# A change to a kernel

A Trainium2 kernel in raw Bass. Each change is traced through the code before it is run; then its result is given, and at the end why.

## The inputs

From the reference program:

~~~python
kernel_name = 'mk_flamingo_gated_d1_seqx_r8_a8e2fe'
~~~

The reference program's inputs, by name, type and shape:

~~~text
x: float32 [4, 256, 256]
ctx_2048: float32 [4, 256, 256]
g_xattn: float32 [1]
g_ffn: float32 [1]
L0_xattn_ln_w: float32 [256]
L0_xattn_ln_b: float32 [256]
L0_xattn_wq: float32 [2048, 256]
L0_xattn_wq_scale: float32 []
L0_xattn_q_in_scale: float32 [256]
L0_xattn_wqx: float32 [2048, 256]
L0_xattn_wqx_scale: float32 []
L0_xattn_qx_in_scale: float32 [256]
L0_xattn_wk: float32 [1024, 256]
L0_xattn_wk_scale: float32 []
L0_xattn_k_in_scale: float32 [256]
L0_xattn_wv: float32 [1024, 256]
L0_xattn_wv_scale: float32 []
L0_xattn_v_in_scale: float32 [256]
L0_xattn_w_kv_x: float32 [2048, 256]
L0_xattn_qln_w: float32 [128]
L0_xattn_qln_b: float32 [128]
L0_xattn_kln_w: float32 [128]
L0_xattn_kln_b: float32 [128]
L0_xattn_qxln_w: float32 [128]
L0_xattn_qxln_b: float32 [128]
L0_xattn_kxln_w: float32 [128]
L0_xattn_kxln_b: float32 [128]
L0_xattn_wproj: float32 [256, 4096]
L0_xattn_proj_w_scale: float32 []
L0_xattn_proj_in_scale: float32 []
L0_xattn_proj_smooth: float32 [4096]
L0_ffn_gate_w: float32 [64, 256]
L0_ffn_gate_up_proj: float32 [64, 256, 192]
L0_ffn_down_proj: float32 [64, 96, 256]
L0_ffn_shared_gate_w: float32 [192, 256]
L0_ffn_shared_up_w: float32 [192, 256]
L0_ffn_shared_down_w: float32 [256, 192]
~~~

## The kernel

This version passes the check below. Parts that the changes do not touch are left out, as marked.

~~~python
import concourse.bass as bass
from concourse import mybir
from contextlib import ExitStack
def flamingo_kernel(nc: bass.Bass, t: dict, out: bass.AP):
    F32 = mybir.dt.float32
    F32R = mybir.dt.float32r
    BF16 = mybir.dt.bfloat16
    U16 = mybir.dt.uint16
    ALU = mybir.AluOpType
    ACT = mybir.ActivationFunctionType
    AX = mybir.AxisListType
    P = 128
    NB, SEQ, H = t["x"].shape
    D = t["L0_xattn_qln_w"].shape[0]
    G = t["L0_xattn_wk"].shape[0] // D
    HPG = t["L0_xattn_wq"].shape[0] // D // G
    T = NB * SEQ
    NT = T // P
    TPB = SEQ // P
    HC = H // P
    NTYPE = 2
    EPS = 1e-5
    E, _, I2 = t["L0_ffn_gate_up_proj"].shape
    I = I2 // 2
    SI = t["L0_ffn_shared_gate_w"].shape[0]
    K = 6
    CAP = 64
    NPAIR = E // 2
    RING = 4
    XW = H + E + 2
    FP8_MAX = 448.0
    SM_SCALE = float(D) ** -0.5
    assert (NB, SEQ, H, D, G, HPG) == (4, 256, 256, 128, 8, 2)
    SCALARS = ["L0_xattn_wq_scale", "L0_xattn_wk_scale", "L0_xattn_wv_scale", "L0_xattn_wqx_scale",
# ... lines 35 to 37 left out
    with ctx:
        def sb(name, shape, dt=F32, of=attn_mem):
            return of.enter_context(nc.sbuf_tensor(name, shape, dt))
        def sem(name):
            return ctx.enter_context(nc.semaphore(name))
# ... lines 43 to 58 left out
        LNW, LNB, INS, QW, KW, SMO = 0, 2, 4, 12, 16, 20
# ... lines 60 to 93 left out
        proj_ps = attn_mem.enter_context(nc.psum_tensor("proj_ps", [P, 2, 512], F32))
        s_ps = attn_mem.enter_context(nc.psum_tensor("s_ps", [P, 2, TPB, SEQ], F32))
        pT_ps = attn_mem.enter_context(nc.psum_tensor("pT_ps", [P, 2, TPB, SEQ], F32))
        aux_ps = attn_mem.enter_context(nc.psum_tensor("aux_ps", [P, 2, 512], F32))
        attn_mem.close()
        def sm(name, shape, dt=F32):
            return sb(name, shape, dt, of=ctx)
# ... lines 101 to 137 left out
        rows_dram = nc.dram_tensor("rows_dram", [T + 1, XW], F32, kind="Internal").ap()
        out_ps = ctx.enter_context(nc.psum_tensor("out_ps", [P, NT, H], F32))
        work_ps = ctx.enter_context(nc.psum_tensor("work_ps", [P, 4, 512], F32))
# ... lines 141 to 161 left out
        aux_filled = sem("aux_filled")
# ... lines 163 to 167 left out
        smooth_ready = sem("smooth_ready")
# ... lines 169 to 231 left out
        PRO = (["vec"] + [f"h{i}" for i in range(4)] + [f"ctx{i}" for i in range(4)]
               + [f"w{i}" for i in range(4)] + ["Tq", "Tk", "Tqx"])
        NPRO = len(PRO)
        assert NPRO % 2 == 0
        def fills(first, last):
            names = []
            for b in range(NB + last):
                prev, cur, nxt = not (first and b == 0), b < NB, not (last and b >= NB - 1)
                names += [("PVx", b)] * prev
                names += [("Tq", b), ("Tk", b)] * nxt
                names += [("W0", b), ("W1", b)] * (b == 2 and not last)
                names += [("Tqx", b)] * nxt + [("OP", b)] * prev
                names += [("W2", b), ("W3", b)] * (b == 2 and not last)
                names += [("WP0", b), ("WP1", b)] * (b == 0)
                names += [("PVs", b)] * cur
            return names
        FIRST, MID, LAST = fills(True, False), fills(False, False), fills(False, True)
        assert len(FIRST) % 2 == 0 and len(MID) % 2 == 0
        class Fill:
            def __init__(self, start, half, i):
                self.bank, self.filled, self.free = i % 2, start + (i + 1), half + i // 2
                self.drained = self.free + 1
        def pro_fill(name):
            return Fill(0, 0, PRO.index(name))
        def fill(g, kind, name, b, back=0):
            skipped = len(MID) - len(FIRST)
            if kind == "first":
                if back:
                    return pro_fill(name)
                return Fill(NPRO, NPRO // 2, FIRST.index((name, b)))
            names = LAST if kind == "last" and not back else MID
            return Fill(g * len(MID) + (NPRO - skipped), g * (len(MID) // 2) + (NPRO - skipped) // 2,
                        names.index((name, b)) - back * len(MID))
        def fill_before(g, kind, name, b):
            return fill(g, kind, name, b - 1) if b > 0 else fill(g, kind, name, NB - 1, back=1)
        def wait(eng, s, value):
            if not (isinstance(value, int) and value <= 0):
                eng.wait_ge(s, value)
        def steps(g, kind):
            last = kind == "last"
            for b in range(NB + last):
                yield b, not (kind == "first" and b == 0), b < NB, not (last and b >= NB - 1)
        def pair_slots(it, kind):
            for u in range(RING + (kind == "last")):
                yield (it * RING + u, u % RING, not (kind == "first" and u == 0), u < RING,
                       not (kind == "last" and u >= RING - 1))
        NIT = NPAIR // RING
# ... lines 279 to 283 left out
        def _(sp):
            sp.dma_start(x_sb[:, :, :], t["x"].rearrange("b (n p) h -> p (b n) h", p=P)).then_inc(x_loaded, 16)
            sp.wait_ge(rows_clear, 1)
            for name, row in (("L0_xattn_ln_w", 0), ("L0_xattn_ln_b", 2), ("L0_xattn_q_in_scale", 4),
                              ("L0_xattn_k_in_scale", 6), ("L0_xattn_v_in_scale", 8),
# ... lines 289 to 292 left out
                n = t[name].shape[0] // P
                sp.dma_start(vec_rows[row:row + n, :], t[name].rearrange("(r p) -> r p", p=P)).then_inc(vec_loaded, 16)
            for i, name in enumerate(SCALARS):
                sp.dma_start(scal[:, i:i + 1], t[name].partition_broadcast(P)).then_inc(scal_loaded, 16)
            sp.dma_start(ctx_raw, t["ctx_2048"].rearrange("b (n p) h -> p (b n) h", p=P)).then_inc(ctx_loaded, 16)
            def load_w(g):
                for name, n, at, off in w_srcs:
                    sp.dma_start(w_raw[:, at:at + n, :],
                                 t[name][bass.ds(g * (n * D) + off, n * D), :].rearrange("(r p) h -> p r h", p=P)
                                 ).then_inc(w_loaded, 16)
            def load_wp(g):
                for ty in range(NTYPE):
                    sp.dma_start(wp_raw[:, :, ty, :],
                                 t["L0_xattn_wproj"][:, bass.ds(g * (HPG * D) + ty * G * HPG * D, HPG * D)]
                                 .rearrange("(o p) d -> p o d", p=P)).then_inc(wp_loaded, 16)
            def load_pair(i, u):
                sp.dma_start(w_up[:, u, :, :, :].rearrange("p e c j -> p (e c) j"),
                             t["L0_ffn_gate_up_proj"][bass.ds(i * 2, 2), :, :].rearrange("e (c p) j -> p (e c) j", p=P)
                             ).then_inc(wx_loaded[u], 16)
                sp.dma_start(w_down[:, u, :, :],
                             t["L0_ffn_down_proj"][bass.ds(i * 2, 2), :, :].rearrange("e i h -> i e h")
                             ).then_inc(wx_loaded[u], 16)
            load_w(0)
            load_wp(0)
            sp.dma_start(gate_raw[:, :], t["L0_ffn_gate_w"]).then_inc(raw_loaded, 16)
            for i, name in enumerate(("L0_ffn_shared_gate_w", "L0_ffn_shared_up_w")):
                sp.dma_start(shared_raw[:, 2 * i:2 * i + 2, :], t[name].rearrange("(a p) h -> p a h", a=2)
# ... lines 320 to 322 left out
            for u in range(RING):
                load_pair(u, u)
            sp.wait_ge(aux_filled, PRO.index("w3") + 1)
            load_w(1)
            sp.wait_ge(aux_filled, fill(0, "first", "WP1", 0).filled)
            load_wp(1)
            sp.wait_ge(aux_filled, fill(0, "first", "W3", 2).filled)
            load_w(2)
            with sp.Fori(1, G - 2) as g:
                sp.wait_ge(aux_filled, fill(g, "mid", "WP1", 0).filled)
                load_wp(g + 1)
                sp.wait_ge(aux_filled, fill(g, "mid", "W3", 2).filled)
                load_w(g + 2)
            sp.wait_ge(aux_filled, fill(G - 2, "mid", "WP1", 0).filled)
            load_wp(G - 1)
            sp.wait_ge(f_const_ready, 3)
            sp.dma_start(rows_dram[T:T + 1, :], zero_row[:, :]).then_inc(rows_stored, 16)
            sp.wait_ge(scores_ready, 1)
            sp.dma_start(rows_dram[0:T, :].rearrange("(n p) w -> p n w", p=P), xs[:, :, :]).then_inc(rows_stored, 16)
            with sp.Fori(1, NIT) as it:
                for u in range(RING):
                    sp.wait_ge(down_done, it * RING + (u - RING + 1))
                    load_pair(it * RING + u, u)
            out_v = out.rearrange("b (n p) h -> p (b n) h", p=P)
            for n in range(0, NT, 2):
                sp.wait_ge(x2_ready, n + 2)
                sp.dma_start(out_v[:, n:n + 2, :], x_sb[:, n:n + 2, :]).then_inc(out_stored, 16)
            sp.wait_ge(out_stored, 16 * (NT // 2))
        @block.gpsimd
        def _(pool):
# ... lines 353 to 364 left out
            def link(ins):
                chain[0] += 1
                ins.then_inc(pool_chain, 1)
            def rstd_of(n, i, tt):
                pool.wait_ge(ss_ready, n * 2 + (tt + 1))
                pool.sem_inc(pool_turn, 1)
                nc.gpsimd.tensor_scalar(var6[:, tt, :], ss[:, tt, :], 1.0 / D, EPS, ALU.mult, ALU.add
                                        ).then_inc(pool_chain, 1)
                pool.wait_ge(pool_chain, n * 2 + (tt + 1))
                if not (isinstance(n, int) and n == 0):
                    pool.wait_ge(qk_normed, n * 2 + (tt - 1))
                nc.gpsimd.tensor_tensor(rstd[:, tt, :], var6[:, tt, :], minus_half[:, 0:6], ALU.pow
                                        ).then_inc(rstd_ready, 1)
            def p_norm(m, r):
                pool.wait_ge(rsum_ready, m + 1)
                pool.sem_inc(pool_turn, 1)
                for st in range(TPB):
                    ins = nc.gpsimd.tensor_scalar(p_sb[:, r, st, :], p_sb[:, r, st, :], rsum[:, r, st:st + 1], 1.0,
                                                  ALU.mult, ALU.mult)
                ins.then_inc(p_ready, 1)
            def round_cat(n, par, ty):
                pool.wait_ge(magic_ready, n * 2 + (ty + 1))
                nc.gpsimd.tensor_tensor(z_bf[:, ty, :], yc_bf[:, ty, :], mg_bf[:, ty, :], ALU.add).then_inc(catq_ready, 1)
                pool.wait_ge(catq_ready, n * 4 + (2 * ty + 1))
                nc.gpsimd.tensor_tensor(catq[:, par, ty * HPG:(ty + 1) * HPG, :].rearrange("p a b -> p (a b)"),
                                        z_bf[:, ty, :], mg_bf[:, ty, :], ALU.subtract).then_inc(catq_ready, 1)
            for tt in range(TPB):
                rstd_of(0, 0, tt)
            def body(g, kind):
                for b, prev, cur, nxt in steps(g, kind):
                    n = g * NB + b
                    for k in range(4):
                        m = g * 16 + (4 * b + k)
                        if (prev or k > 0) and (cur or k == 0):
                            p_norm(m - 1, (k - 1) % 4)
                        if nxt and k < 2:
                            rstd_of(n + 1, 0, k)
                        if prev and k == 0:
                            round_cat(n - 1, (b - 1) % 2, 0)
                        if prev and k == 2:
                            round_cat(n - 1, (b - 1) % 2, 1)
            body(0, "first")
            with pool.Fori(1, G - 1) as g:
                body(g, "mid")
# ... lines 409 to 415 left out
            nc.gpsimd.iota(from_end[:, :], pattern=[[-1, T]], base=T, channel_multiplier=0,
                           allow_small_or_imprecise_dtypes=True).then_inc(f_const_ready, 1)
            nc.gpsimd.iota(iota_t[:, :], pattern=[[1, T]], base=0, channel_multiplier=0,
                           allow_small_or_imprecise_dtypes=True).then_inc(f_const_ready, 1)
            pool.wait_ge(f_const_clear, 1)
            nc.gpsimd.affine_select(out=pick[:, :, :], in_=pick[:, :, :], compare_op=ALU.not_equal, fill=1.0,
# ... lines 422 to 424 left out
            pool.wait_ge(rows_stored, 32)
            def gathers(it, first):
                if not first:
                    for u in range(RING):
# ... lines 429 to 446 left out
        def _(act):
            def evac(f, out_, func, **kw):
                return nc.scalar.activation(out_, aux_ps[:, f.bank, :], func, **kw)
            act.wait_ge(vec_ready, 1)
            for i in range(4):
                f = pro_fill(f"h{i}")
                c, half = i // 2, i % 2
                act.wait_ge(aux_filled, f.filled)
                evac(f, yT[:, c, half * 512:(half + 1) * 512], ACT.Identity,
                     scale=vec[:, LNW + c:LNW + c + 1], bias=vec[:, LNB + c:LNB + c + 1]).then_inc(aux_free[f.bank], 1)
# ... lines 457 to 461 left out
            def w_hi(i, f):
                c, x = i // 2, i % 2
                dst = wT[:, 0, c, x * 512:(x + 1) * 512]
                act.wait_ge(aux_filled, f.filled)
                src = aux_ps[:, f.bank, :]
                if x == 0:
                    nc.scalar.activation(dst[:, 0:256], src[:, 0:256], ACT.Copy, scale=wscale[:, 0, c:c + 1])
                    nc.scalar.activation(dst[:, 256:384], src[:, 256:384], ACT.Copy, scale=wscale[:, 1, c:c + 1])
                    nc.scalar.activation(dst[:, 384:512], src[:, 384:512], ACT.Copy, scale=wscale[:, 2, c:c + 1]
                                         ).then_inc(whi_ready, 1)
                else:
                    nc.scalar.activation(dst[:, 0:256], src[:, 0:256], ACT.Copy, scale=wscale[:, 3, c:c + 1])
                    nc.scalar.activation(dst[:, 256:512], src[:, 256:512], ACT.Copy).then_inc(whi_ready, 1)
# ... lines 475 to 477 left out
            def squares(n, b4, tt):
                act.wait_ge(proj_done, n * 2 + (tt + 1))
                wait(act, ss_ready, n * 2 + (tt - 1))
                pv = proj_ps[:, :, :]
                nc.scalar.activation(sq[:, tt, :].rearrange("p (a b) -> p a b", a=2), pv[:, :, 0:3 * D],
                                     ACT.Square).then_inc(sq_ready, 1)
                nc.scalar.activation(v_sb[:, b4, tt, :, :], pv[:, :, 3 * D:4 * D], ACT.Copy).then_inc(v_ready, 1)
            def evac_Tq(n, par, ty, f):
                act.wait_ge(aux_filled, f.filled)
                w = QW + 2 * ty
                nc.scalar.activation(qT[:, par, ty, :, :].rearrange("p a b -> p (a b)"), aux_ps[:, f.bank, :],
                                     ACT.Identity, scale=vec[:, w:w + 1], bias=vec[:, w + 1:w + 2]
                                     ).then_inc(aux_free[f.bank], 1)
            def evac_Tk(n, par, f):
                act.wait_ge(aux_filled, f.filled)
                for ty in range(NTYPE):
                    w = KW + 2 * ty
                    ins = nc.scalar.activation(kT[:, par, ty, :], aux_ps[:, f.bank, ty * SEQ:(ty + 1) * SEQ],
                                               ACT.Identity, scale=vec[:, w:w + 1], bias=vec[:, w + 1:w + 2])
                ins.then_inc(aux_free[f.bank], 1)
# ... lines 498 to 502 left out
            def exps(m, r):
                act.wait_ge(max_ready, m + 1)
                wait(act, pT_filled, m - 3)
                for st in range(TPB):
                    ins = nc.scalar.activation(p_sb[:, r, st, :], s_ps[:, r % 2, st, :], ACT.Exp,
                                               bias=negmax[:, r, st:st + 1],
                                               accum_out=psum_row[:, r, st:st + 1])
                ins.then_inc(exp_done, 1)
            def y_of(n, ty, f):
                act.wait_ge(aux_filled, f.filled)
                wait(act, magic_ready, n * 2 + (ty - 1))
                for h in range(HPG):
                    ins = nc.scalar.activation(y_bf[:, ty, h * SEQ:(h + 1) * SEQ],
                                               aux_ps[:, f.bank, h * SEQ:(h + 1) * SEQ], ACT.Copy,
                                               scale=smooth_g[:, 2 * ty + h:2 * ty + h + 1])
                ins.then_inc(aux_free[f.bank], 1)
            def shared_T(n):
                act.wait_ge(shared_T_filled, n + 1)
                nc.scalar.activation(s_actT[:, n % 2, :, :].rearrange("p a s -> p (a s)"),
                                     work_ps[0:SI // 2, 3, 0:2 * P], ACT.Copy).then_inc(shared_T_ready, 1)
            def body(g, kind):
                for b, prev, cur, nxt in steps(g, kind):
                    n = g * NB + b
                    if prev:
                        act.wait_ge(smooth_ready, g + (1 if b > 0 else 0))
                        y_of(n - 1, 0, fill_before(g, kind, "PVs", b))
                    if cur:
                        exps(g * 16 + 4 * b, 0)
                    if nxt:
                        squares(n + 1, (b + 1) % NB, 0)
                    if cur:
                        exps(g * 16 + (4 * b + 1), 1)
                    if nxt:
                        squares(n + 1, (b + 1) % NB, 1)
                    if prev:
                        y_of(n - 1, 1, fill(g, kind, "PVx", b))
                    if cur:
                        exps(g * 16 + (4 * b + 2), 2)
                    if nxt:
                        evac_Tq(n + 1, (b + 1) % 2, 0, fill(g, kind, "Tq", b))
                        evac_Tk(n + 1, (b + 1) % 2, fill(g, kind, "Tk", b))
                    if b == 2 and kind != "last":
                        w_hi(0, fill(g, kind, "W0", b))
                        w_hi(1, fill(g, kind, "W1", b))
                    if cur:
                        exps(g * 16 + (4 * b + 3), 3)
                    if nxt:
                        evac_Tq(n + 1, (b + 1) % 2, 1, fill(g, kind, "Tqx", b))
                    if b == 2 and kind != "last":
                        w_hi(2, fill(g, kind, "W2", b))
                        w_hi(3, fill(g, kind, "W3", b))
                    if b == 0:
                        for i in range(2):
                            f = fill(g, kind, f"WP{i}", b)
                            act.wait_ge(aux_filled, f.filled)
                            nc.scalar.activation(wpT[:, 0, 2 * i:2 * i + 2, :].rearrange("p a b -> p (a b)"),
                                                 aux_ps[:, f.bank, :], ACT.Copy).then_inc(wphi_ready, 1)
# ... lines 560 to 587 left out
            def eo_hi(i, u):
                act.wait_ge(down_done, i + 1)
                wait(act, combined, i)
                nc.scalar.activation(eo[:, 0, :], work_ps[:, 3, 0:H], ACT.Copy, scale=w_slot[:, u % 2:u % 2 + 1]
                                     ).then_inc(eo_hi_ready, 1)
            def evac_gxT(i, u):
                act.wait_ge(gxT_filled, i + 1)
                wait(act, up_done, i - 1)
                nc.scalar.activation(gxT[:, u % 2, :, :].rearrange("p c s -> p (c s)"), work_ps[:, 0, 0:HC * P],
                                     ACT.Copy).then_inc(gxT_ready, 1)
            def silus(i):
                act.wait_ge(up_done, i + 1)
                nc.scalar.activation(silu_g[:, :], work_ps[:, 1, 0:I], ACT.Silu).then_inc(silu_ready, 1)
# ... lines 601 to 614 left out
        def _(dve):
            chain = [0]
            def link(ins):
                chain[0] += 1
                ins.then_inc(dve_chain, 1)
                dve.wait_ge(dve_chain, chain[0])
# ... lines 621 to 672 left out
            def w_lo(i, f, count):
                c, x = i // 2, i % 2
                hi = wT[:, 0, c, x * 512:(x + 1) * 512].bitcast(F32)
                lo = wT[:, 1, c, x * 512:(x + 1) * 512]
                src = aux_ps[:, f.bank, :]
                dve.wait_ge(whi_ready, count)
                if x == 0:
                    for a, e, ty in ((0, 256, 0), (256, 384, 1), (384, 512, 2)):
                        ins = nc.vector.scalar_tensor_tensor(lo[:, a:e], src[:, a:e], wscale[:, ty, c:c + 1],
                                                             hi[:, a:e], ALU.mult, ALU.subtract)
                else:
                    nc.vector.scalar_tensor_tensor(lo[:, 0:256], src[:, 0:256], wscale[:, 3, c:c + 1],
                                                   hi[:, 0:256], ALU.mult, ALU.subtract)
                    ins = nc.vector.tensor_tensor(lo[:, 256:512], src[:, 256:512], hi[:, 256:512], ALU.subtract)
                ins.then_inc(aux_free[f.bank], 1)
            for i in range(4):
                w_lo(i, pro_fill(f"w{i}"), i + 1)
            def normed(n, tt):
                dve.wait_ge(sq_ready, n * 2 + (tt + 1))
                nc.vector.tensor_reduce(ss[:, tt, :], sq[:, tt, :].rearrange("p (a d) -> p a d", d=D), AX.X, ALU.add
                                        ).then_inc(ss_ready, 1)
            def scaled(n, tt, f):
                dve.wait_ge(rstd_ready, n * 2 + (tt + 1))
                dve.wait_ge(v_ready, n * 2 + (tt + 1))
                if f is not None:
                    dve.wait_ge(aux_filled, f.filled)
                nc.vector.tensor_tensor(
                    qk_tok[:, tt, :].rearrange("p (x a d) -> p x a d", x=2, d=D),
                    proj_ps[:, :, 0:3 * D].rearrange("p x (a d) -> p x a d", d=D),
                    rstd[:, tt, :].rearrange("p (x a) -> p x a", x=2).unsqueeze(3).to_broadcast([P, 2, 3, D]),
                    ALU.mult).then_inc(qk_normed, 1)
# ... lines 704 to 706 left out
            def maxes(m, r):
                dve.wait_ge(s_ready, m + 1)
                nc.vector.tensor_reduce(negmax[:, r, :], s_ps[:, r % 2, :, :], AX.X, ALU.max, negate=True
                                        ).then_inc(max_ready, 1)
            def recip(m, r):
                dve.wait_ge(exp_done, m + 1)
                nc.vector.reciprocal(rsum[:, r, :], psum_row[:, r, :]).then_inc(rsum_ready, 1)
            def evac_pT(m, r, f):
                dve.wait_ge(pT_filled, m + 1)
                if f is not None:
                    dve.wait_ge(aux_filled, f.filled)
                nc.vector.tensor_copy(pT_sb[:, r // 2, r % 2, :, :], pT_ps[:, r % 2, :, :]).then_inc(pT_ready, 1)
            def magic(n, ty, f):
                dve.wait_ge(aux_free[f.bank], f.drained)
                wait(dve, catq_ready, (n - 1) * 4 + 2 * (ty + 1))
                nc.vector.tensor_scalar(yc_bf[:, ty, :], y_bf[:, ty, :], FP8_MAX, -FP8_MAX, ALU.min, ALU.max
                                        ).then_inc(round_chain, 1)
                dve.wait_ge(round_chain, n * 4 + (2 * ty + 1))
                nc.vector.tensor_scalar(ex_bf[:, ty, :].bitcast(U16), yc_bf[:, ty, :].bitcast(U16), 0x7F80, None,
                                        ALU.bitwise_and).then_inc(round_chain, 1)
                dve.wait_ge(round_chain, n * 4 + (2 * ty + 2))
                nc.vector.tensor_scalar(mg_bf[:, ty, :], ex_bf[:, ty, :], 2.0 ** -6, 24.0, ALU.max, ALU.mult
                                        ).then_inc(magic_ready, 1)
            def add_acc(b, f):
                dve.wait_ge(aux_filled, f.filled)
                dst = acc[:, TPB * b:TPB * (b + 1), :].rearrange("p a b -> p (a b)")
                nc.vector.tensor_tensor(dst, aux_ps[:, f.bank, :], dst, ALU.add
                                        ).then_inc(aux_free[f.bank], 1)
            def body(g, kind):
                for b, prev, cur, nxt in steps(g, kind):
                    n = g * NB + b
                    for k in range(4):
                        m = g * 16 + (4 * b + k)
                        if cur:
                            maxes(m, k)
                        if (prev or k > 0) and (cur or k == 0):
                            recip(m - 1, (k - 1) % 4)
                        if nxt and k < 2:
                            normed(n + 1, k)
                        if (prev or k > 1) and (cur or k <= 1):
                            n_used = n - 1 if k < 2 else n
                            f = None
                            if not (isinstance(n_used, int) and n_used == 0):
                                f = fill_before(g, kind, "PVx" if k < 2 else "PVs", b)
                            evac_pT(m - 2, (k - 2) % 4, f)
                        if prev and k == 0:
                            magic(n - 1, 0, fill_before(g, kind, "PVs", b))
                        if nxt and k < 2:
                            f = fill_before(g, kind, "Tqx", b)
                            scaled(n + 1, k, f)
                        if prev and k == 2:
                            magic(n - 1, 1, fill(g, kind, "PVx", b))
                        if b == 0 and k == 2:
                            for ty in range(NTYPE):
                                ins = nc.vector.tensor_copy(smooth_g[:, 2 * ty:2 * ty + 2],
                                                            rvec[:, bass.ds(g * HPG + (SMO + ty * G * HPG), HPG)])
                            ins.then_inc(smooth_ready, 1)
                        if k == 3 and prev:
                            add_acc((b - 1) % NB, fill(g, kind, "OP", b))
                        if b == 2 and kind != "last" and k >= 2:
                            for i in (2 * k - 4, 2 * k - 3):
                                w_lo(i, fill(g, kind, f"W{i}", b), g * 4 + (4 + i + 1))
                        if b == 0 and k == 3:
                            for i in range(2):
                                f = fill(g, kind, f"WP{i}", b)
                                dve.wait_ge(wphi_ready, g * 2 + (i + 1))
                                blk = slice(2 * i, 2 * i + 2)
                                nc.vector.tensor_tensor(wpT[:, 1, blk, :].rearrange("p a b -> p (a b)"),
                                                        aux_ps[:, f.bank, :],
                                                        wpT[:, 0, blk, :].rearrange("p a b -> p (a b)").bitcast(F32),
                                                        ALU.subtract).then_inc(aux_free[f.bank], 1)
# ... lines 778 to 818 left out
            link(ins)
            nc.vector.tensor_scalar(mask[:, :, :], marked[:, :, 0:E], -2.0, None, ALU.is_equal).then_inc(mask_ready, 1)
            def shared_mult(n):
                dve.wait_ge(shared_silu_ready, n + 1)
                wait(dve, shared_T_filled, n - 1)
                nc.vector.tensor_tensor(s_act[:, n % 2, :], work_ps[:, 1 + n % 2, SI:2 * SI], sg_act[:, n % 2, :],
                                        ALU.mult).then_inc(shared_act_ready, 1)
# ... lines 826 to 853 left out
            def eo_lo(i, u):
                dve.wait_ge(eo_hi_ready, i + 1)
                nc.vector.scalar_tensor_tensor(eo[:, 1, :], work_ps[:, 3, 0:H], w_slot[:, u % 2:u % 2 + 1],
                                               eo[:, 0, :].bitcast(F32), ALU.mult, ALU.subtract).then_inc(eo_ready, 1)
            def build_onehot(i, u):
                wait(dve, combined, i - 1)
                nc.vector.tensor_scalar(onehot[:, u % 2, :], iota_t[:, :], tok_slot[:, bass.ds(i, 1)], None,
                                        ALU.is_equal).then_inc(onehot_ready, 1)
            def gated(i):
                dve.wait_ge(silu_ready, i + 1)
                wait(dve, hidT_filled, i)
                nc.vector.tensor_tensor(hid[:, :], work_ps[:, 1, I:2 * I], silu_g[:, :], ALU.mult
                                        ).then_inc(hid_ready, 1)
            def evac_hidT(i):
                dve.wait_ge(hidT_filled, i + 1)
                wait(dve, down_done, i)
                nc.vector.tensor_copy(hidT[:, :], work_ps[0:I, 2, 0:P]).then_inc(hidT_ready, 1)
# ... lines 871 to 889 left out
        def _(pe):
# ... lines 891 to 906 left out
            def fill_w(i, f):
                c, x = i // 2, i % 2
                wait(pe, aux_free[f.bank], f.free)
                for j in range(4):
                    blk = w_raw[:, 4 * x + j, c * P:(c + 1) * P]
                    dst = aux_ps[:, f.bank, j * P:(j + 1) * P]
                    if j < 3:
                        ins = nc.tensor.matmul(dst, blk, center[:, :], start=True, stop=True)
                    else:
                        ins = nc.tensor.transpose(dst, blk, ident[:, :])
                ins.then_inc(aux_filled, 1)
# ... lines 918 to 920 left out
            def project(n, b4, tt):
                wait(pe, qk_normed, n * 2 + tt)
                wait(pe, v_ready, n * 2 + tt)
                tok = slice(b4 * SEQ + tt * P, b4 * SEQ + (tt + 1) * P)
                for ty, bank, at, width in ((0, 0, 0, 256), (1, 0, 256, 128), (2, 0, 384, 128), (3, 1, 0, 256)):
                    dst = proj_ps[:, bank, at:at + width]
                    for c in range(HC):
                        for part in range(2):
                            nc.tensor.matmul(dst, xq[:, ty, c, tok], wT[:, part, c, bank * 512 + at:bank * 512 + at + width],
                                             start=(c == 0 and part == 0), stop=(c == HC - 1 and part == 1))
                terms = [(c, a, w) for c in range(HC) for a, w in ((0, 0), (0, 1), (1, 0))]
                for i, (c, a, w) in enumerate(terms):
                    ins = nc.tensor.matmul(proj_ps[:, 1, 256:512], ctxT[:, a, c, tok], wT[:, w, c, 768:1024],
                                           start=(i == 0), stop=(i == len(terms) - 1))
                ins.then_inc(proj_done, 1)
            def fill_T(which, f):
                pe_free(f)
                at = {"Tq": (0, 1), "Tk": (2, 5), "Tqx": (3, 4)}[which]
                for a, blk in enumerate(at):
                    for tt in range(TPB):
                        ins = nc.tensor.transpose(aux_ps[:, f.bank, a * SEQ + tt * P:a * SEQ + (tt + 1) * P],
                                                  qk_tok[:, tt, blk * D:(blk + 1) * D], ident[:, :])
                ins.then_inc(aux_filled, 1)
            def pe_free(f):
                wait(pe, aux_free[f.bank], f.free)
# ... lines 946 to 952 left out
            for which in ("Tq", "Tk", "Tqx"):
                fill_T(which, pro_fill(which))
            def scores(g, kind, b, k):
                m = g * 16 + (4 * b + k)
                ty, h, par = k // 2, k % 2, b % 2
                wait(pe, exp_done, m - 1)
                for st in range(TPB):
                    ins = nc.tensor.matmul(s_ps[:, k % 2, st, :], qT[:, par, ty, h, st * P:(st + 1) * P],
                                           kT[:, par, ty, :], start=True, stop=True)
                ins.then_inc(s_ready, 1)
            def fill_pT(m, r):
                pe.wait_ge(p_ready, m + 1)
                wait(pe, pT_ready, m - 1)
                for tt in range(TPB):
                    for st in range(TPB):
                        ins = nc.tensor.transpose(pT_ps[:, r % 2, tt, st * P:(st + 1) * P],
                                                  p_sb[:, r, st, tt * P:(tt + 1) * P], ident[:, :])
                ins.then_inc(pT_filled, 1)
            def fill_pv(n, b4, ty, f):
                pe_free(f)
                pe.wait_ge(pT_ready, n * 4 + 2 * (ty + 1))
                for tt in range(TPB):
                    ins = nc.tensor.matmul(aux_ps[:, f.bank, :], v_sb[:, b4, tt, ty, :], pT_sb[:, ty, :, tt, :],
                                           start=(tt == 0), stop=(tt == TPB - 1))
                ins.then_inc(aux_filled, 1)
            def fill_op(n, par, f):
                pe_free(f)
                pe.wait_ge(catq_ready, n * 4 + 4)
                for tt in range(TPB):
                    for blk in range(NTYPE * HPG):
                        for part in range(2):
                            ins = nc.tensor.matmul(aux_ps[:, f.bank, tt * H:(tt + 1) * H],
                                                   catq[:, par, blk, tt * P:(tt + 1) * P], wpT[:, part, blk, :],
                                                   start=(blk == 0 and part == 0),
                                                   stop=(blk == NTYPE * HPG - 1 and part == 1))
                ins.then_inc(aux_filled, 1)
            def fill_wp(i, f):
                pe_free(f)
                for h in range(HPG):
                    for o in range(2):
                        ins = nc.tensor.transpose(aux_ps[:, f.bank, h * H + o * P:h * H + (o + 1) * P],
                                                  wp_raw[:, o, i, h * D:(h + 1) * D], ident[:, :])
                ins.then_inc(aux_filled, 1)
            def body(g, kind):
                for b, prev, cur, nxt in steps(g, kind):
                    n = g * NB + b
                    m = g * 16 + 4 * b
                    if cur:
                        wait_T(g, kind, b)
                        scores(g, kind, b, 0)
                    if nxt:
                        if b == NB - 1:
                            wait_W(g, kind)
                        project(n + 1, (b + 1) % NB, 0)
                    if prev:
                        fill_pT(m - 1, 3)
                    if cur:
                        scores(g, kind, b, 1)
                    if nxt:
                        project(n + 1, (b + 1) % NB, 1)
                    if prev:
                        fill_pv(n - 1, (b - 1) % NB, 1, fill(g, kind, "PVx", b))
                    if cur:
                        fill_pT(m, 0)
                    if cur:
                        scores(g, kind, b, 2)
                    if nxt:
                        pe.wait_ge(qk_normed, n * 2 + 4)
                        fill_T("Tq", fill(g, kind, "Tq", b))
                        fill_T("Tk", fill(g, kind, "Tk", b))
                    if b == 2 and kind != "last":
                        pe.wait_ge(w_loaded, g * 96 + 192)
                        fill_w(0, fill(g, kind, "W0", b))
                        fill_w(1, fill(g, kind, "W1", b))
                    if cur:
                        fill_pT(m + 1, 1)
                    if cur:
                        scores(g, kind, b, 3)
                    if nxt:
                        fill_T("Tqx", fill(g, kind, "Tqx", b))
                    if prev:
                        if b == 1:
                            wait_WP(g, kind)
                        fill_op(n - 1, (b - 1) % 2, fill(g, kind, "OP", b))
                    if b == 2 and kind != "last":
                        fill_w(2, fill(g, kind, "W2", b))
                        fill_w(3, fill(g, kind, "W3", b))
                    if b == 0:
                        pe.wait_ge(wp_loaded, g * 32 + 32)
                        for i in range(2):
                            fill_wp(i, fill(g, kind, f"WP{i}", b))
                    if cur:
                        fill_pv(n, b, 0, fill(g, kind, "PVs", b))
                    if cur:
                        fill_pT(m + 2, 2)
            def wait_T(g, kind, b):
                for name in ("Tq", "Tk", "Tqx"):
                    f = fill_before(g, kind, name, b)
                    pe.wait_ge(aux_free[f.bank], f.drained)
            def wait_W(g, kind):
                for name in ("W2", "W3"):
                    f = fill(g, kind, name, 2)
                    pe.wait_ge(aux_free[f.bank], f.drained)
            def wait_WP(g, kind):
                for name in ("WP0", "WP1"):
                    f = fill(g, kind, name, 0)
                    pe.wait_ge(aux_free[f.bank], f.drained)
            body(0, "first")
            with pe.Fori(1, G - 1) as g:
# ... lines 1062 to 1091 left out
            def shared_up(n):
                wait(pe, shared_act_ready, n - 1)
                for c in range(HC):
                    ins = nc.tensor.matmul(work_ps[:, 1 + n % 2, 0:2 * SI], hxT[:, c, n * P:(n + 1) * P],
                                           sguT[:, c, :], start=(c == 0), stop=(c == HC - 1))
                ins.then_inc(shared_up_done, 1)
            def shared_transpose(n):
                pe.wait_ge(shared_act_ready, n + 1)
                wait(pe, shared_T_ready, n)
                for a in range(2):
                    ins = nc.tensor.transpose(work_ps[0:SI // 2, 3, a * P:(a + 1) * P],
                                              s_act[:, n % 2, a * (SI // 2):(a + 1) * (SI // 2)], ident[:, :])
                ins.then_inc(shared_T_filled, 1)
            def shared_down(n):
                pe.wait_ge(shared_T_ready, n + 1)
                for a in range(2):
                    nc.tensor.matmul(out_ps[:, n, :], s_actT[:, n % 2, a, :], sdT[:, a, :],
                                     start=(a == 0 and n % 2 == 0), stop=False, skip_group_check=True)
# ... lines 1110 to 1128 left out
            def transpose_gx(it, i, u):
                pe.wait_ge(gx_loaded[u], it * 16 + 16)
                wait(pe, gxT_ready, i)
                for c in range(HC):
                    ins = nc.tensor.transpose(work_ps[:, 0, c * P:(c + 1) * P], gx[:, u, c * P:(c + 1) * P], ident[:, :])
                ins.then_inc(gxT_filled, 1)
# ... lines 1135 to 1151 left out
            def transpose_hid(i):
                pe.wait_ge(hid_ready, i + 1)
                wait(pe, hidT_ready, i)
                nc.tensor.transpose(work_ps[0:I, 2, 0:P], hid[:, :], ident[:, :]).then_inc(hidT_filled, 1)
# ... lines 1156 to 1184 left out
_OUT = (4, 256, 256)
def kernel(**inputs):
# ... lines 1187 to 1192 left out
    for name in sorted(inputs):
# ... lines 1194 to 1197 left out
        args[name] = nc.dram_tensor(f"in_{name}", a.shape, _mybir.dt.from_np(a.dtype), kind="ExternalInput").ap()
    out = nc.dram_tensor("out_0", _OUT, _mybir.dt.float32, kind="ExternalOutput").ap()
# ... lines 1200 to 1203 left out
~~~

## The check

Each version is built for the chip and then run in the instruction-level simulator with its race detector on. The run must end, and the outputs must be finite and agree with the reference within bounds. A version can fail by a data race, a semaphore race, a deadlock, NaN or inf, wrong values, a read of memory that it has not written, or a refusal by the build. The simulator fills memory that was never written with NaN and refuses most reads of bytes that still belong to an earlier tile.

## Change 1, to the kernel above

~~~diff
--- before.py
+++ after.py
@@ -233,19 +233,22 @@
                + [f"w{i}" for i in range(4)] + ["Tq", "Tk", "Tqx"])
         NPRO = len(PRO)
         assert NPRO % 2 == 0
-        def fills(first, last):
+        def steps(kind):
+            first, last = kind == "first", kind == "last"
+            for b in range(NB + 2 * last):
+                yield (b, not (first and b == 0) and not b == NB + 1, not (first and b <= 1), b < NB,
+                       not (last and b >= NB - 1))
+        def fills(kind):
             names = []
-            for b in range(NB + last):
-                prev, cur, nxt = not (first and b == 0), b < NB, not (last and b >= NB - 1)
-                names += [("PVx", b)] * prev
-                names += [("Tq", b), ("Tk", b)] * nxt
-                names += [("W0", b), ("W1", b)] * (b == 2 and not last)
-                names += [("Tqx", b)] * nxt + [("OP", b)] * prev
-                names += [("W2", b), ("W3", b)] * (b == 2 and not last)
-                names += [("WP0", b), ("WP1", b)] * (b == 0)
-                names += [("PVs", b)] * cur
+            for b, p1, p2, cur, nxt in steps(kind):
+                names += [("PVs", b)] * p1
+                names += [("OP", b)] * p2 + [("Tq", b)] * nxt
+                names += [("W0", b), ("W1", b)] * (b == 2 and kind != "last")
+                names += [("Tk", b), ("Tqx", b)] * nxt + [("PVx", b)] * p1
+                names += [("W2", b), ("W3", b)] * (b == 2 and kind != "last")
+                names += [("WP0", b), ("WP1", b)] * (b == 1)
             return names
-        FIRST, MID, LAST = fills(True, False), fills(False, False), fills(False, True)
+        FIRST, MID, LAST = fills("first"), fills("mid"), fills("last")
         assert len(FIRST) % 2 == 0 and len(MID) % 2 == 0
         class Fill:
             def __init__(self, start, half, i):
@@ -267,10 +270,6 @@
         def wait(eng, s, value):
             if not (isinstance(value, int) and value <= 0):
                 eng.wait_ge(s, value)
-        def steps(g, kind):
-            last = kind == "last"
-            for b in range(NB + last):
-                yield b, not (kind == "first" and b == 0), b < NB, not (last and b >= NB - 1)
         def pair_slots(it, kind):
             for u in range(RING + (kind == "last")):
                 yield (it * RING + u, u % RING, not (kind == "first" and u == 0), u < RING,
@@ -324,16 +323,16 @@
                 load_pair(u, u)
             sp.wait_ge(aux_filled, PRO.index("w3") + 1)
             load_w(1)
-            sp.wait_ge(aux_filled, fill(0, "first", "WP1", 0).filled)
+            sp.wait_ge(aux_filled, fill(0, "first", "WP1", 1).filled)
             load_wp(1)
             sp.wait_ge(aux_filled, fill(0, "first", "W3", 2).filled)
             load_w(2)
             with sp.Fori(1, G - 2) as g:
-                sp.wait_ge(aux_filled, fill(g, "mid", "WP1", 0).filled)
+                sp.wait_ge(aux_filled, fill(g, "mid", "WP1", 1).filled)
                 load_wp(g + 1)
                 sp.wait_ge(aux_filled, fill(g, "mid", "W3", 2).filled)
                 load_w(g + 2)
-            sp.wait_ge(aux_filled, fill(G - 2, "mid", "WP1", 0).filled)
+            sp.wait_ge(aux_filled, fill(G - 2, "mid", "WP1", 1).filled)
             load_wp(G - 1)
             sp.wait_ge(f_const_ready, 3)
             sp.dma_start(rows_dram[T:T + 1, :], zero_row[:, :]).then_inc(rows_stored, 16)
@@ -391,18 +390,18 @@
             for tt in range(TPB):
                 rstd_of(0, 0, tt)
             def body(g, kind):
-                for b, prev, cur, nxt in steps(g, kind):
+                for b, p1, p2, cur, nxt in steps(kind):
                     n = g * NB + b
                     for k in range(4):
                         m = g * 16 + (4 * b + k)
-                        if (prev or k > 0) and (cur or k == 0):
+                        if cur if k > 0 else p1:
                             p_norm(m - 1, (k - 1) % 4)
                         if nxt and k < 2:
                             rstd_of(n + 1, 0, k)
-                        if prev and k == 0:
+                        if p2 and k == 0:
+                            round_cat(n - 2, b % 2, 1)
+                        if p1 and k == 2:
                             round_cat(n - 1, (b - 1) % 2, 0)
-                        if prev and k == 2:
-                            round_cat(n - 1, (b - 1) % 2, 1)
             body(0, "first")
             with pool.Fori(1, G - 1) as g:
                 body(g, "mid")
@@ -521,29 +520,31 @@
                 nc.scalar.activation(s_actT[:, n % 2, :, :].rearrange("p a s -> p (a s)"),
                                      work_ps[0:SI // 2, 3, 0:2 * P], ACT.Copy).then_inc(shared_T_ready, 1)
             def body(g, kind):
-                for b, prev, cur, nxt in steps(g, kind):
+                for b, p1, p2, cur, nxt in steps(kind):
                     n = g * NB + b
-                    if prev:
-                        act.wait_ge(smooth_ready, g + (1 if b > 0 else 0))
-                        y_of(n - 1, 0, fill_before(g, kind, "PVs", b))
+                    if p2:
+                        act.wait_ge(smooth_ready, g + (1 if b > 1 else 0))
+                        y_of(n - 2, 1, fill_before(g, kind, "PVx", b))
                     if cur:
                         exps(g * 16 + 4 * b, 0)
                     if nxt:
                         squares(n + 1, (b + 1) % NB, 0)
+                    if p1:
+                        act.wait_ge(smooth_ready, g + (1 if b > 0 else 0))
+                        y_of(n - 1, 0, fill(g, kind, "PVs", b))
                     if cur:
                         exps(g * 16 + (4 * b + 1), 1)
                     if nxt:
                         squares(n + 1, (b + 1) % NB, 1)
-                    if prev:
-                        y_of(n - 1, 1, fill(g, kind, "PVx", b))
                     if cur:
                         exps(g * 16 + (4 * b + 2), 2)
                     if nxt:
                         evac_Tq(n + 1, (b + 1) % 2, 0, fill(g, kind, "Tq", b))
-                        evac_Tk(n + 1, (b + 1) % 2, fill(g, kind, "Tk", b))
                     if b == 2 and kind != "last":
                         w_hi(0, fill(g, kind, "W0", b))
                         w_hi(1, fill(g, kind, "W1", b))
+                    if nxt:
+                        evac_Tk(n + 1, (b + 1) % 2, fill(g, kind, "Tk", b))
                     if cur:
                         exps(g * 16 + (4 * b + 3), 3)
                     if nxt:
@@ -551,7 +552,7 @@
                     if b == 2 and kind != "last":
                         w_hi(2, fill(g, kind, "W2", b))
                         w_hi(3, fill(g, kind, "W3", b))
-                    if b == 0:
+                    if b == 1:
                         for i in range(2):
                             f = fill(g, kind, f"WP{i}", b)
                             act.wait_ge(aux_filled, f.filled)
@@ -733,40 +734,37 @@
                 nc.vector.tensor_tensor(dst, aux_ps[:, f.bank, :], dst, ALU.add
                                         ).then_inc(aux_free[f.bank], 1)
             def body(g, kind):
-                for b, prev, cur, nxt in steps(g, kind):
+                for b, p1, p2, cur, nxt in steps(kind):
                     n = g * NB + b
                     for k in range(4):
                         m = g * 16 + (4 * b + k)
                         if cur:
                             maxes(m, k)
-                        if (prev or k > 0) and (cur or k == 0):
+                        if cur if k > 0 else p1:
                             recip(m - 1, (k - 1) % 4)
                         if nxt and k < 2:
                             normed(n + 1, k)
-                        if (prev or k > 1) and (cur or k <= 1):
-                            n_used = n - 1 if k < 2 else n
-                            f = None
-                            if not (isinstance(n_used, int) and n_used == 0):
-                                f = fill_before(g, kind, "PVx" if k < 2 else "PVs", b)
-                            evac_pT(m - 2, (k - 2) % 4, f)
-                        if prev and k == 0:
-                            magic(n - 1, 0, fill_before(g, kind, "PVs", b))
-                        if nxt and k < 2:
-                            f = fill_before(g, kind, "Tqx", b)
-                            scaled(n + 1, k, f)
-                        if prev and k == 2:
-                            magic(n - 1, 1, fill(g, kind, "PVx", b))
-                        if b == 0 and k == 2:
+                        if p2 and k == 0:
+                            magic(n - 2, 1, fill_before(g, kind, "PVx", b))
+                        if b == 1 and k == 0:
                             for ty in range(NTYPE):
                                 ins = nc.vector.tensor_copy(smooth_g[:, 2 * ty:2 * ty + 2],
                                                             rvec[:, bass.ds(g * HPG + (SMO + ty * G * HPG), HPG)])
                             ins.then_inc(smooth_ready, 1)
-                        if k == 3 and prev:
-                            add_acc((b - 1) % NB, fill(g, kind, "OP", b))
+                        if k < 2 and p1:
+                            evac_pT(m - 2, k + 2, fill_before(g, kind, "PVx", b) if p2 else None)
+                        if k >= 2 and cur:
+                            evac_pT(m - 2, k - 2, fill(g, kind, "PVs", b) if p1 else None)
+                        if nxt and k < 2:
+                            scaled(n + 1, k, fill_before(g, kind, "Tqx", b))
+                        if p2 and k == 2:
+                            add_acc((b - 2) % NB, fill(g, kind, "OP", b))
                         if b == 2 and kind != "last" and k >= 2:
                             for i in (2 * k - 4, 2 * k - 3):
                                 w_lo(i, fill(g, kind, f"W{i}", b), g * 4 + (4 + i + 1))
-                        if b == 0 and k == 3:
+                        if p1 and k == 2:
+                            magic(n - 1, 0, fill(g, kind, "PVs", b))
+                        if b == 1 and k == 3:
                             for i in range(2):
                                 f = fill(g, kind, f"WP{i}", b)
                                 dve.wait_ge(wphi_ready, g * 2 + (i + 1))
@@ -994,59 +992,59 @@
                                                   wp_raw[:, o, i, h * D:(h + 1) * D], ident[:, :])
                 ins.then_inc(aux_filled, 1)
             def body(g, kind):
-                for b, prev, cur, nxt in steps(g, kind):
+                for b, p1, p2, cur, nxt in steps(kind):
                     n = g * NB + b
                     m = g * 16 + 4 * b
                     if cur:
-                        wait_T(g, kind, b)
+                        wait_T(g, kind, b, ("Tq", "Tk"))
                         scores(g, kind, b, 0)
+                    if p1:
+                        fill_pT(m - 2, 2)
                     if nxt:
                         if b == NB - 1:
                             wait_W(g, kind)
                         project(n + 1, (b + 1) % NB, 0)
-                    if prev:
+                    if cur:
+                        scores(g, kind, b, 1)
+                    if p1:
+                        fill_pv(n - 1, (b - 1) % NB, 0, fill(g, kind, "PVs", b))
                         fill_pT(m - 1, 3)
-                    if cur:
-                        scores(g, kind, b, 1)
                     if nxt:
                         project(n + 1, (b + 1) % NB, 1)
-                    if prev:
-                        fill_pv(n - 1, (b - 1) % NB, 1, fill(g, kind, "PVx", b))
-                    if cur:
+                    if cur:
+                        wait_T(g, kind, b, ("Tqx",))
+                        scores(g, kind, b, 2)
                         fill_pT(m, 0)
-                    if cur:
-                        scores(g, kind, b, 2)
+                    if p2:
+                        if b == 2:
+                            wait_WP(g, kind)
+                        fill_op(n - 2, b % 2, fill(g, kind, "OP", b))
                     if nxt:
                         pe.wait_ge(qk_normed, n * 2 + 4)
                         fill_T("Tq", fill(g, kind, "Tq", b))
-                        fill_T("Tk", fill(g, kind, "Tk", b))
                     if b == 2 and kind != "last":
                         pe.wait_ge(w_loaded, g * 96 + 192)
                         fill_w(0, fill(g, kind, "W0", b))
                         fill_w(1, fill(g, kind, "W1", b))
-                    if cur:
-                        fill_pT(m + 1, 1)
+                    if nxt:
+                        fill_T("Tk", fill(g, kind, "Tk", b))
                     if cur:
                         scores(g, kind, b, 3)
                     if nxt:
                         fill_T("Tqx", fill(g, kind, "Tqx", b))
-                    if prev:
-                        if b == 1:
-                            wait_WP(g, kind)
-                        fill_op(n - 1, (b - 1) % 2, fill(g, kind, "OP", b))
+                    if cur:
+                        fill_pT(m + 1, 1)
+                    if p1:
+                        fill_pv(n - 1, (b - 1) % NB, 1, fill(g, kind, "PVx", b))
                     if b == 2 and kind != "last":
                         fill_w(2, fill(g, kind, "W2", b))
                         fill_w(3, fill(g, kind, "W3", b))
-                    if b == 0:
+                    if b == 1:
                         pe.wait_ge(wp_loaded, g * 32 + 32)
                         for i in range(2):
                             fill_wp(i, fill(g, kind, f"WP{i}", b))
-                    if cur:
-                        fill_pv(n, b, 0, fill(g, kind, "PVs", b))
-                    if cur:
-                        fill_pT(m + 2, 2)
-            def wait_T(g, kind, b):
-                for name in ("Tq", "Tk", "Tqx"):
+            def wait_T(g, kind, b, names):
+                for name in names:
                     f = fill_before(g, kind, name, b)
                     pe.wait_ge(aux_free[f.bank], f.drained)
             def wait_W(g, kind):
@@ -1055,7 +1053,7 @@
                     pe.wait_ge(aux_free[f.bank], f.drained)
             def wait_WP(g, kind):
                 for name in ("WP0", "WP1"):
-                    f = fill(g, kind, name, 0)
+                    f = fill(g, kind, name, 1)
                     pe.wait_ge(aux_free[f.bank], f.drained)
             body(0, "first")
             with pe.Fori(1, G - 1) as g:
~~~

### Trace

1. The hunks in diff order.
- `steps(kind)` gains `p1`, `p2` and a second tail trip. `fills(kind)` reorders the `aux_ps` fills: PVs, OP, Tq, W0, W1, Tk, Tqx, PVx, W2, W3, with WP0 and WP1 now at b == 1.
- The old `steps(g, kind)` is removed.
- SP: the `load_wp` waits name `("WP1", 1)`.
- Pool: `p_norm` conditions; `round_cat(n - 2, b % 2, 1)` at k = 0 and `round_cat(n - 1, ..., 0)` at k = 2 (`catq`, `catq_ready`).
- ACT: `y_of(n - 2, 1)` opens a step, `y_of(n - 1, 0)` follows the first squares, Tk moves behind W1, WP moves to b == 1.
- DVE: `magic`, the `smooth_g` copy, `evac_pT`, `add_acc` and the WP low parts move.
- PE: `fill_pT`, `fill_pv`, `fill_op`, `fill_T` and `fill_wp` are reordered; `wait_T` takes names.
- `wait_WP` uses b = 1.

2. Lists and counts. NPRO is 1+4+4+4+3 = 16.
FIRST: b0 holds Tq 0, Tk 1, Tqx 2. b1 holds PVs 3, Tq 4, Tk 5, Tqx 6, PVx 7, WP0 8, WP1 9. b2 has ten names and b3 six, 26 in all.
MID is 6+8+10+6 = 30, so `skipped` is 4. For g = 1 the start is 30+16-4 = 42 = 16+26. Both lengths are even and the counts meet. PE's body emits the same order as the list, so the fill indices agree with issue.

3. `smooth_g`: may DVE overwrite it at b == 1 while ACT still reads the old group's factors? At b = 1 of a middle trip, `magic(n - 2, 1, fill_before(g, kind, "PVx", b))` precedes the copy and waits `aux_free` for `f.drained`. That increment comes from `y_of(n - 2, 1)`, the last reader of the old values. ACT's `smooth_ready` values (g for b ≤ 1 on the `n - 2` call, g + 1 for b ≥ 1 on the `n - 1` call) pick the right group. Closed by the `magic` wait.

4. `catq`: does `round_cat(n - 1, (b - 1) % 2, 0)` overwrite batch n - 3 before OP has read it? OP of n - 3 is issued at step b - 1. `magic(n - 1, 0)` waits for the drain of PVs at step b, a later matmul on PE. The Trainium skill's TensorE page says matmuls start and complete in program order, so PVs filled implies OP finished. The order of `round_cat` calls stays (0,0), (0,1), (1,0), which fits `n * 4 + (2 * ty + 1)`.

5. `pT_sb` and `wpT`: types are overwritten after their reader. `evac_pT(m - 2, k + 2, ...)` waits for PVx of the previous step, and `evac_pT(m - 2, k - 2, ...)` for PVs of this step. `wpT` is rewritten only after the WP fills, which PE issues behind the OP of b = 1, and `wait_WP` at b == 2 guards the first use. Both close.

6. Bank reuse in `aux_ps`. `Fill` gives `self.bank, self.filled, self.free = i % 2, start + (i + 1), half + i // 2`, so a fill of index i needs index i - 2 drained. For the first body, start is 16 and half is 8. At b = 0, Tq 0, Tk 1 and Tqx 2 are each drained by ACT within that step. At b = 1:
- PVs 3, bank 1, free 9: needs Tk 1 drained, done by ACT at b = 0.
- Tq 4, bank 0, free 10: needs Tqx 2, done by ACT at b = 0.
- Tk 5, bank 1, free 10: needs PVs 3, drained by `y_of(0, 0)` after `squares(n + 1, 0)` of this step.
- Tqx 6, bank 0, free 11: needs Tq 4, drained by ACT after `exps` 2.
- PVx 7, bank 1, free 11: needs Tk 5, drained before `exps` 3.
- WP0 8, bank 0, free 12: needs Tqx 6, drained after `exps` 3.
- WP1 9, bank 1, free 12: needs PVx 7, whose `drained` is 8 + 3 + 1 = 12.

7. Who drains PVx 7? The only printed drain is ACT's `y_of(n - 2, 1, fill_before(g, kind, "PVx", b))`, under `if p2:`. For batch 0 this is step b = 2, at its head; at b = 1 of the first body `p2` is False. DVE's `magic` only waits on that count.

8. Does ACT reach b = 2 before WP1 is needed? At the end of step b = 1 ACT runs `if b == 1:` and, for both i, `act.wait_ge(aux_filled, f.filled)`. For WP1 that is 16 + 10 = 26. PE's `fill_wp(1, ...)` begins with `pe_free(f)`, which is `wait(pe, aux_free[f.bank], f.free)`: `aux_free[1]` ≥ 12.
Increments on bank 1 up to there are 8 from the prologue, then Tk 1, PVs 3 and Tk 5: 11. The twelfth is `y_of(0, 1)`, behind ACT's wait for 26. PE stands at 11 of 12; `aux_filled` stands at 25 of 26.

9. Could another engine supply the twelfth? The remaining increment on this bank would be DVE's `tensor_tensor(wpT[:, 1, ...])` for WP1 itself, which waits `wphi_ready` at 2 from ACT's second copy, held by the same wait. `add_acc` first runs at b = 2, for a bank 0 or 1 fill that PE has not issued yet. Nothing else can increment it here. The cycle is ACT → PE → ACT on every schedule.

10. Does the old order have the same shape? There PVx was drained within its own step (`y_of(n - 1, 1, fill(g, kind, "PVx", b))`), ahead of WP. The move to the next step's head removes that. The same cycle recurs at b = 2: Tqx, PVx, W2, W3 are consecutive, W3 shares the bank of PVx, and ACT's `w_hi(3, ...)` waits for W3 before step 3.

11. Do earlier waits stop it sooner? Up to PVx at b = 1: `fill_pT(m - 2, 2)` needs `p_norm` of step 0 k = 3, `project` needs `scaled`, and `scores` 3 needs `exps` 1. Each producer sits ahead of its consumer, so the machine arrives at WP1.

12. Weighing: buffer reuse in steps 3 to 5 holds. The fault of steps 6 to 9 depends on program order alone and is met in the first group. The forecast is a deadlock: PE waits for `aux_free[1]` = 12 while ACT waits for `aux_filled` = 26.

Verdict before the run: it deadlocks (chance of passing: 3 in 100).

### Result

The version deadlocked.

~~~text
DeadlockException: Deadlock detected!
simulate(): machine quiescent with 21 timeline(s) still parked — deadlock:
  core 0 I-1034: parked on SemWait { wait: SyncWait { sync_type: semaphore, id: 121, ant_name: Some("aux_filled"), wait_mode: sem_ge_imm, wait_value: Some(26), wait_reg: None }, receive_overhead_ns: 8 }
  core 0 I-106: parked on SemWait { wait: SyncWait { sync_type: semaphore, id: 121, ant_name: Some("aux_filled"), wait_mode: sem_ge_imm, wait_value: Some(26), wait_reg: None }, receive_overhead_ns: 0 }
  core 0 I-2092: parked on SemWait { wait: SyncWait { sync_type: semaphore, id: 126, ant_name: Some("wphi_ready"), wait_mode: sem_ge_imm, wait_value: Some(2), wait_reg: None }, receive_overhead_ns: 7 }
  core 0 I-341: parked on SemWait { wait: SyncWait { sync_type: semaphore, id: 139, ant_name: Some("rsum_ready"), wait_mode: sem_ge_imm, wait_value: Some(8), wait_reg: None }, receive_overhead_ns: 8 }
[cut]
~~~

## Trying a fix

Steps 6 to 10 found it. The two waits for `aux_filled` 26 fit ACT's WP1 wait and SP's `load_wp(1)`; `wphi_ready` 2 is DVE's. PE's line is cut. WP1 and W3 must not stand two places after PVx within its step, since `y_of` drains it one step later.

~~~diff
--- before.py
+++ after.py
@@ -245,7 +245,8 @@
                 names += [("OP", b)] * p2 + [("Tq", b)] * nxt
                 names += [("W0", b), ("W1", b)] * (b == 2 and kind != "last")
-                names += [("Tk", b), ("Tqx", b)] * nxt + [("PVx", b)] * p1
+                names += [("Tk", b), ("Tqx", b)] * nxt
                 names += [("W2", b), ("W3", b)] * (b == 2 and kind != "last")
                 names += [("WP0", b), ("WP1", b)] * (b == 1)
+                names += [("PVx", b)] * p1
             return names
         FIRST, MID, LAST = fills("first"), fills("mid"), fills("last")
@@ -1035,6 +1036,4 @@
                     if cur:
                         fill_pT(m + 1, 1)
-                    if p1:
-                        fill_pv(n - 1, (b - 1) % NB, 1, fill(g, kind, "PVx", b))
                     if b == 2 and kind != "last":
                         fill_w(2, fill(g, kind, "W2", b))
@@ -1044,4 +1043,6 @@
                         for i in range(2):
                             fill_wp(i, fill(g, kind, f"WP{i}", b))
+                    if p1:
+                        fill_pv(n - 1, (b - 1) % NB, 1, fill(g, kind, "PVx", b))
             def wait_T(g, kind, b, names):
                 for name in names:
~~~

WP1 now needs Tqx and W3 needs Tqx, both drained by ACT beforehand. PVx needs WP0 or W2, drained by DVE at k = 3 without PVx; the next step's OP needs PVx, drained at ACT's head. Lengths stay 26 and 30, and PE's order matches the lists. The DVE, Pool and ACT waits recount without a cycle. Left-out code after the bodies is the remaining risk, since it may assume the old tail. Chance of passing: 86 in 100.

The patched version passed the check.

The pass confirms that both edits together close the cycle, and the left-out code accepted the new tail; the patched version was not run on a chip. The patch cures the fault and keeps the later `y_of` drain. It gives up PVx's place ahead of the weight fills: at b = 1 PVx now also stands behind PE's `wp_loaded` wait. The same reorder covers W3 at b = 2, which no run tested alone.

## Why change 1 failed

The rule comes from the code: `free = half + i // 2` makes fill i wait for the drain of fill i - 2. For PVx the passing kernel met it because ACT ran `y_of(n - 1, 1, fill(g, kind, "PVx", b))` in PVx's own step, before it waited for any fill issued after PVx.

With PVx moved behind the weight fills, WP0 and WP1 of the first group become indices 7 and 8, needing Tk 5 and Tqx 6. The cycle is cured, not silenced. A chip would hang too: both waits are real semaphore waits in the engine programs (chip not run).

The trace in hindsight. The forecast of a deadlock was right, by the right cause. Steps 7 to 9 decided it, and they hold. The result settles that the machine reaches WP1 (step 11) and that DVE stops at the second `wphi_ready`, as step 9 says. Step 10 names the same cycle at b = 2 through W3; that was not reached, and the patched version lacks it, since PVx follows W3 there. The prologue's 8 in step 8 follows `NPRO // 2`, since some of its drains stand in left-out lines; the other deciding lines are printed.

To carry over. When a drain moves to a later step of a ring of two banks, check the fill issued two places after the one it drains: before it reaches the moved drain, the draining engine must not wait, directly or through another engine, for that fill or for anything that the filling engine issues behind it.
